# A change to a kernel

A Trainium2 kernel in Tile. Each change is traced through the code before it is run; then its result is given, and at the end why.

## The inputs

From the reference program:

~~~python
kernel_name = 'mk_gnn_resnorm_d4_gnn_r8_887f20'
~~~

The reference program's inputs, by name, type and shape:

~~~text
x: float32 [1250, 1024]
src: int32 [21250]
dst: int32 [21250]
L0_gnn_qmask: float32 [50, 60, 2]
L0_gnn_W1: float32 [1024, 512]
L0_gnn_b1: float32 [512]
L0_gnn_gate_w: float32 [4, 1024, 1]
L0_gnn_gate_b: float32 [4, 1]
L1_gnn_W_self0: float32 [1024, 1024]
L1_gnn_W_neigh0: float32 [1024, 1024]
L1_gnn_b0: float32 [1024]
L1_gnn_W_self1: float32 [1024, 1024]
L1_gnn_W_neigh1: float32 [1024, 1024]
L1_gnn_b1: float32 [1024]
L2_gnn_W: float32 [1024, 1024]
L2_gnn_a: float32 [1, 2048]
L3_gnn_W: float32 [1024, 1024]
L3_gnn_b: float32 [1024]
~~~

## The kernel

This version passes the check below. Parts that the changes do not touch are left out, as marked.

~~~python
import math
from contextlib import ExitStack
import concourse.bass as bass
import concourse.tile as tile
from concourse import mybir
F32 = mybir.dt.float32
F16 = mybir.dt.float16
BF16 = mybir.dt.bfloat16
I32 = mybir.dt.int32
U8 = mybir.dt.uint8
AF = mybir.ActivationFunctionType
OP = mybir.AluOpType
AX = mybir.AxisListType
PSUM = bass.MemoryType.PSUM
DRAM = bass.MemoryType.DRAM
P = 128
N = 1250
D = 1024
H = 512
E = 21250
EB = 125
NB = 170
NT = 10
KD = 8
NK = 4
SZ = [min(P, N - P * i) for i in range(NT)]
OFF = [P * i for i in range(NT)]
CH = [(0, 384, 0, 3), (384, 384, 3, 6), (768, 482, 6, 10)]
FW = 209
SUB = 64
GA = (0, 260)
GB = (260, 520)
HALF = [(0, 5, 0, 640), (5, 10, 640, 610)]
EG = [(0, 4, 0, 512, 2), (4, 8, 512, 512, 2), (8, 10, 1024, 226, 4)]
HC = [(0, 342), (342, 342), (684, 341)]
EPS = 1e-5
BG0, BG1, BG2, BG3, BG4, BG5, BG6 = 20, 3, 3, 1, 8, 1000, 1
class Scales:
    def __init__(self, split):
        p = (lambda e: 2.0 ** e) if split else (lambda e: 1.0)
        self.x = p(8)
        self.w = p(10)
        self.g = p(8)
        self.m = p(8)
        self.n = p(10)
        self.h = p(7)
        self.y = p(7)
        self.h2 = p(8)
        self.e = p(9)
        self.z = p(7)
class Net:
    def __init__(self, tc, a, split):
        self.tc, self.nc, self.a, self.split = tc, tc.nc, a, split
        self.s = Scales(split)
        self.parts = (0, 1) if split else (0,)
        self.nflag = 0
    def pair(self, pool, shape, tag, name):
        if self.split:
            return pool.tile([P, 2] + shape, F16, tag=tag, name=name)
        return pool.tile([P, 1] + shape, F32, tag=tag, name=name)
    def terms(self, lf, rf):
        if not self.split:
            return [(lf(0), rf(0))]
        return [(lf(0), rf(0)), (lf(0), rf(1)), (lf(1), rf(0))]
    def product(self, ps, terms, first=True, last=True):
        n = len(terms)
        for t, (l, r) in enumerate(terms):
            self.nc.tensor.matmul(ps, l, r, start=(first and t == 0), stop=(last and t == n - 1))
    def flag(self, sz):
        if not self.split:
            return None
        c = self.nflag
        self.nflag += 1
        assert c < self.FL.shape[1]
        return self.FL[:sz, c:c + 1]
    def cut(self, dst, src, scale, sz, watch=False, act_scale=None):
        nc = self.nc
        if not self.split:
            nc.vector.tensor_scalar(dst(0), src, scale, None, op0=OP.mult)
            return
        if isinstance(scale, float):
            nc.scalar.activation(dst(0), src, AF.Copy, scale=scale)
        else:
            nc.scalar.activation(dst(0), src, AF.Identity, scale=scale)
        nc.vector.scalar_tensor_tensor(dst(1), src, scale, dst(0), op0=OP.mult, op1=OP.subtract,
                                       accum_out=self.flag(sz) if watch else None)
    def setup(self, ctx):
        nc, tc = self.nc, self.tc
        self.cp = ctx.enter_context(tc.tile_pool(name="cp", bufs=1))
        self.pp = ctx.enter_context(tc.tile_pool(name="pp", bufs=6, space=PSUM))
        self.dp = ctx.enter_context(tc.tile_pool(name="dp", bufs=1, space=DRAM))
        cp = self.cp
        self.identf = cp.tile([P, P], F32, name="identf")
        jp = cp.tile([P, P], I32, name="jp")
        nc.gpsimd.iota(jp, pattern=[[1, P]], base=0, channel_multiplier=-1)
        nc.vector.tensor_scalar(self.identf, jp, 0.0, None, op0=OP.is_equal)
        self.ident = self.identf
        if self.split:
            self.ident = cp.tile([P, P], F16, name="ident")
            nc.vector.tensor_copy(self.ident, self.identf)
        self.epsc = cp.tile([P, 1], F32, name="epsc")
        nc.vector.memset(self.epsc, EPS)
        self.gb = cp.tile([P, NK], F32, name="gb")
        nc.sync.dma_start(self.gb, bass.AP(tensor=self.a["gate_b"].tensor, offset=0, ap=[[0, P], [1, NK]]))
        self.b0 = cp.tile([P, KD], F32, name="b0")
        nc.sync.dma_start(self.b0, self.a["b0"].rearrange("(m p) -> p m", p=P))
        if self.s.h != 1.0:
            nc.vector.tensor_scalar(self.b0, self.b0, self.s.h, None, op0=OP.mult)
        self.deg = cp.tile([P, NT], F32, name="deg")
        nc.vector.memset(self.deg, 1.0)
        self.al = cp.tile([P, NT], F32, name="al")
        self.ar = cp.tile([P, NT], F32, name="ar")
        nc.vector.memset(self.al, 0.0)
        nc.vector.memset(self.ar, 0.0)
        self.vars = cp.tile([P, 3, NT], F32, name="vars")
        nc.vector.memset(self.vars, 1.0)
        if self.split:
            self.FL = cp.tile([P, 128], F32, name="FL")
            nc.vector.memset(self.FL, 0.0)
        fc = F16 if self.split else F32
        self.Cd = self.dp.tile([N, N], fc, name="Cd")
        self.CTd = self.dp.tile([N, N], fc, name="CTd")
        self.RAd = self.dp.tile([N, H], F32, name="RAd")
        self.X1d = self.dp.tile([N, D], F32, name="X1d")
        self.X2d = self.dp.tile([N, D], F32, name="X2d")
        self.X3d = self.dp.tile([N, D], F32, name="X3d")
        self.ctp = ctx.enter_context(tc.tile_pool(name="ctp", bufs=1 if self.split else 2))
        self.rowp = ctx.enter_context(tc.tile_pool(name="rowp", bufs=2))
    def ps(self, name="ps"):
        return self.pp.tile([P, 512], F32, tag="ps", name=name)
    def tp(self, shape, dt, name="tp"):
        return self.pp.tile(shape, dt, tag="tp", name=name, bufs=2)
    def row(self, cols, name):
        nc = self.nc
        t = self.rowp.tile([P, N], F32, tag="row", name=name)
        for i0 in range(0, NT, 4):
            i1 = min(NT, i0 + 4)
            ps = self.tp([P, 512], F32, "prow")
            for i in range(i0, i1):
                nc.tensor.transpose(ps[:, (i - i0) * P:(i - i0) * P + SZ[i]],
                                    cols[i].to_broadcast([SZ[i], P]), self.identf[:SZ[i], :SZ[i]])
            e = min(N, i1 * P)
            nc.vector.tensor_copy(t[:, i0 * P:e], ps[:, :e - i0 * P])
        return t
    def load_b(self, name, n, tag="row"):
        t = self.rowp.tile([P, n], F32, tag=tag, name=name)
        ap = self.a[name]
        self.nc.sync.dma_start(t, bass.AP(tensor=ap.tensor, offset=ap.offset, ap=[[0, P], [1, n]]))
        return t
    def edges(self, bp):
        nc = self.nc
        ei = bp.tile([EB, 2, NB], I32, name="ei")
        nc.sync.dma_start(ei[:, 1], self.a["dst"])
        nc.sync.dma_start(ei[:, 0], self.a["src"])
        self.ef = bp.tile([EB, 2, NB], F32, name="ef")
        nc.vector.tensor_copy(self.ef, ei)
        w = FW + 1 if self.split else NT * P
        self.iota = bp.tile([P, w], F16, name="iota")
        nc.gpsimd.iota(self.iota, pattern=[[1, w]], base=0, channel_multiplier=0,
                       allow_small_or_imprecise_dtypes=True)
    def counts_banded(self, bp):
        nc, tc = self.nc, self.tc
        self.edges(bp)
        src, dst = self.ef[:, 0], self.ef[:, 1]
        r = bp.tile([EB, NB], F32, name="er")
        v = bp.tile([EB, NB], F32, name="ev")
        g = bp.tile([EB, NB], F32, name="eg")
        nc.vector.tensor_copy(r, src)
        nc.vector.memset(v, 1.0)
        for f in range(1, 6):
            nc.vector.tensor_scalar(g, src, float(FW * f), None, op0=OP.is_ge)
            nc.vector.scalar_tensor_tensor(r, g, -float(FW), r, op0=OP.mult, op1=OP.add)
            nc.vector.scalar_tensor_tensor(v, g, 16.0 ** f - 16.0 ** (f - 1), v, op0=OP.mult, op1=OP.add)
        over = bp.tile([P, 1], F32, name="over")
        nc.vector.memset(over, -(2.0 ** 24 - 1) * 2.0 ** 20)
        self.degs = self.cp.tile([P, 2, NT], F32, name="degs")
        nc.vector.memset(self.degs, 0.5)
        bands = []
        for n0 in range(0, N, SUB):
            n1 = min(N, n0 + SUB)
            lo, hi = ((n * E / N, 4.75 * math.sqrt(2e4 * n / N * (1 - n / N))) for n in (n0, n1))
            bands.append((n0, n1, max(0, math.floor((lo[0] - lo[1]) / EB)),
                          min(NB, math.ceil((hi[0] + hi[1]) / EB))))
        width = max(hi - lo for _, _, lo, hi in bands)
        iota2 = bp.tile([EB, width, SUB], F16, name="iota2")
        nc.gpsimd.iota(iota2, pattern=[[0, width], [1, SUB]], base=0, channel_multiplier=0,
                       allow_small_or_imprecise_dtypes=True)
        self.CT = self.ctp.tile([P, NT, N], F16, tag="ct", name="CT")
        S, targets, rows = {}, {}, {}
        def prepare(u):
            if u >= len(bands):
                return
            n0, n1, lo, hi = bands[u]
            nb, w = hi - lo, n1 - n0
            dsh = bp.tile([EB, width], F32, tag="dsh", name="dsh", bufs=2)
            nc.vector.tensor_scalar(dsh[:, :nb], dst[:, lo:hi], -float(n0), None, op0=OP.add)
            drep = bp.tile([EB, width, SUB], F16, tag="drep", name="drep", bufs=2)
            nc.scalar.activation(drep[:, :nb], dsh[:, :nb, None].to_broadcast([EB, nb, SUB]), AF.Copy)
            t = bp.tile([EB, width, SUB], BF16, tag="W", name="W", bufs=3)
            nc.vector.tensor_tensor(t[:, :nb], drep[:, :nb], iota2[:, :nb], op=OP.is_equal)
            targets[u] = t
# ... lines 202 to 204 left out
        def build(i):
            sz = SZ[i]
            ps = self.ps("psC")
            for u in range(per * i, min(per * (i + 1), len(bands))):
# ... lines 209 to 211 left out
                for b in range(lo, hi):
                    if b not in S:
                        S[b] = bp.tile([EB, FW], BF16, tag="S", name="S", bufs=14)
                        nc.vector.tensor_scalar(S[b], self.iota[:EB, :FW], r[:, b:b + 1], v[:, b:b + 1],
                                                op0=OP.is_equal, op1=OP.mult)
                        yield
                    nc.tensor.matmul(ps[r0:r1, :FW], t[:, b - lo, :r1 - r0], S[b], start=(b == lo),
                                     stop=(b == hi - 1))
                prepare(u + per)
            v32 = bp.tile([P, FW], I32, name="v32", tag="v32", bufs=2)
            nib = bp.tile([P, 2, FW], I32, name="nib", tag="nib", bufs=2)
            c16 = bp.tile([P, 6 * FW], F16, name="c16", tag="c16", bufs=2)
            nc.scalar.activation(v32[:sz], ps[:sz, :FW], AF.Copy)
            nc.scalar.activation(nib[:sz, 0].bitcast(F32), ps[:sz, :FW], AF.Relu, bias=over[:sz], scale=2.0 ** 20,
                                 accum_out=self.flag(sz))
            nc.vector.tensor_scalar(nib[:sz, 0], v32[:sz], 0x0F0F0F, None, op0=OP.bitwise_and)
# ... lines 228 to 235 left out
        def turn(i):
            sz, c16 = SZ[i], rows.pop(i)
            for j0, j1 in ((0, 8), (8, 10)):
                t = self.tp([P, 8, P], F16, "tpC")
                for j in range(j0, j1):
                    nc.tensor.transpose(t[:SZ[j], j - j0, :sz], c16[:sz, OFF[j]:OFF[j] + SZ[j]],
                                        self.ident[:sz, :sz])
                full = [j for j in range(j0, j1) if SZ[j] == P]
                nc.scalar.activation(self.CT[:, full[0]:full[-1] + 1, OFF[i]:OFF[i] + sz],
                                     t[:, :len(full), :sz], AF.Copy)
                if j1 == NT:
                    nc.scalar.activation(self.CT[:SZ[9], 9, OFF[i]:OFF[i] + sz], t[:SZ[9], 9 - j0, :sz],
                                         AF.Copy)
        return build, turn
    def counts_general(self, bp):
        nc = self.nc
        self.edges(bp)
        src, dst = self.ef[:, 0], self.ef[:, 1]
        cs = [(0, 418), (418, 416), (834, 416)]
        for i in range(NT):
            ps = [self.ps(f"psC{c}") for c in range(3)]
            for b in range(NB):
                s = bp.tile([EB, N], BF16, tag="S", name="S", bufs=3)
                w = bp.tile([EB, P], BF16, tag="W", name="W", bufs=3)
                nc.vector.tensor_scalar(s, self.iota[:EB, :N], src[:, b:b + 1], None, op0=OP.is_equal)
                nc.vector.tensor_scalar(w[:, :SZ[i]], self.iota[:EB, OFF[i]:OFF[i] + SZ[i]], dst[:, b:b + 1],
                                        None, op0=OP.is_equal)
                for c, (o, n) in enumerate(cs):
                    nc.tensor.matmul(ps[c][:SZ[i], :n], w[:, :SZ[i]], s[:, o:o + n], start=(b == 0),
                                     stop=(b == NB - 1))
            cr = bp.tile([P, N], F32, tag="cr", name="cr", bufs=2)
            for c, (o, n) in enumerate(cs):
                nc.vector.tensor_copy(cr[:SZ[i], o:o + n], ps[c][:SZ[i], :n])
            nc.vector.reduce_sum(self.deg[:SZ[i], i:i + 1], cr[:SZ[i]], axis=AX.X)
            nc.sync.dma_start(self.Cd[OFF[i]:OFF[i] + SZ[i], :], cr[:SZ[i]])
            for j in range(NT):
                t = self.tp([P, P], F32, "tpC")
                nc.tensor.transpose(t[:SZ[j], :SZ[i]], cr[:SZ[i], OFF[j]:OFF[j] + SZ[j]],
                                    self.identf[:SZ[i], :SZ[i]])
                ct = bp.tile([P, P], F32, tag="ctt", name="ctt", bufs=3)
                nc.vector.tensor_copy(ct[:SZ[j], :SZ[i]], t[:SZ[j], :SZ[i]])
                nc.sync.dma_start(self.CTd[OFF[j]:OFF[j] + SZ[j], OFF[i]:OFF[i] + SZ[i]], ct[:SZ[j], :SZ[i]])
    def ct(self, j):
        if self.split:
            return self.CT[:SZ[j], j]
        t = self.ctp.tile([P, N], F32, tag="ct", name="ctj")
        self.nc.sync.dma_start(t[:SZ[j]], self.CTd[OFF[j]:OFF[j] + SZ[j], :])
        return t[:SZ[j]]
    def ct3(self, j):
        t = self.ct(j)
        if not self.split:
            self.nc.vector.tensor_add(t[:, OFF[j]:OFF[j] + SZ[j]], t[:, OFF[j]:OFF[j] + SZ[j]],
                                      self.identf[:SZ[j], :SZ[j]])
        return t
    def c(self, d):
        if self.split:
            return self.C[:SZ[d], d]
        t = self.ctp.tile([P, N], F32, tag="ct", name="cd")
        self.nc.sync.dma_start(t[:SZ[d]], self.Cd[OFF[d]:OFF[d] + SZ[d], :])
        return t[:SZ[d]]
    def load_counts(self, d, name, plus=False):
        nc = self.nc
        t = self.ctp.tile([P, NT, N], F16, tag="ct", name=name)
        for j in range(NT):
            nc.sync.dma_start(t[:SZ[j], j], d[OFF[j]:OFF[j] + SZ[j], :])
        if plus:
            for j in range(NT):
                nc.vector.tensor_add(t[:SZ[j], j, OFF[j]:OFF[j] + SZ[j]], t[:SZ[j], j, OFF[j]:OFF[j] + SZ[j]],
                                     self.ident[:SZ[j], :SZ[j]])
        return t
    def refine(self, y, d, pool, name):
        nc = self.nc
        t = pool.tile(list(y.shape), F32, name=name, tag=name)
        nc.vector.tensor_mul(t, y, y)
        nc.vector.tensor_mul(t, t, d)
        nc.vector.tensor_scalar(t, t, -0.5, 1.5, op0=OP.mult, op1=OP.add)
        nc.vector.tensor_mul(y, y, t)
    def degrees(self):
# ... lines 314 to 316 left out
        d1 = cp.tile([P, NT], F32, name="d1")
        nc.vector.tensor_scalar(d1, self.deg, 1.0, None, op0=OP.max)
        self.dinv1 = cp.tile([P, NT], F32, name="dinv1")
        nc.vector.reciprocal(self.dinv1, d1)
        dis = cp.tile([P, NT], F32, name="dis")
        nc.scalar.activation(dis, self.dinv1, AF.Sqrt)
        self.refine(dis, d1, cp, "nr")
        d3 = cp.tile([P, NT], F32, name="d3")
        nc.vector.tensor_scalar(d3, self.deg, 1.0, None, op0=OP.add)
        i3 = cp.tile([P, NT], F32, name="i3")
        nc.vector.reciprocal(i3, d3)
        self.dinv3 = cp.tile([P, NT], F32, name="dinv3")
        nc.scalar.activation(self.dinv3, i3, AF.Sqrt)
        self.refine(self.dinv3, d3, cp, "nr")
        def scaled(x, f, name):
            t = cp.tile([P, NT], F32, name=name)
            nc.vector.tensor_scalar(t, x, f, None, op0=OP.mult)
            return t
        self.disg = scaled(dis, s.g, "disg")
# ... lines 336 to 339 left out
    def norm(self, r, sz, pool, stat=None):
        nc = self.nc
        st = pool.tile([P, 2, 6], F32, tag="st", name="st", bufs=2)
        for c in range(2):
            nc.vector.bn_stats(st[:sz, c], r[:sz, c * 512:(c + 1) * 512])
        mean, y = self.moments(st, sz, pool, stat)
        nc.vector.tensor_scalar(r[:sz], r[:sz], mean, y, op0=OP.subtract, op1=OP.mult)
    def moments(self, st, sz, pool, stat):
        nc = self.nc
        mv = pool.tile([P, 2], F32, tag="mv", name="mv", bufs=2)
        nc.vector.bn_aggr(mv[:sz], st[:sz].rearrange("p a b -> p (a b)"))
        if stat is not None and self.split:
            nc.gpsimd.tensor_copy(stat[:sz], mv[:sz, 1:2])
        q = pool.tile([P, 4], F32, tag="q", name="q", bufs=2)
        v, sd, y, t = (q[:sz, c:c + 1] for c in range(4))
        nc.scalar.activation(sd, mv[:sz, 1:2], AF.Sqrt, bias=self.epsc[:sz])
        nc.vector.tensor_scalar(v, mv[:sz, 1:2], EPS, None, op0=OP.add)
        nc.vector.reciprocal(y, sd)
        nc.vector.scalar_tensor_tensor(t, y, v, y, op0=OP.mult, op1=OP.mult)
        nc.vector.tensor_scalar(t, t, -0.5, 1.5, op0=OP.mult, op1=OP.add)
        nc.vector.tensor_mul(y, y, t)
        return mv[:sz, 0:1], y
    def transposed(self, src, i, dst):
        nc, sz = self.nc, SZ[i]
        nb = 8 if self.split else 4
        for p in self.parts:
            for m0 in range(0, KD, nb):
                t = self.tp([P, nb, P], F16 if self.split else F32, "tpX")
                for m in range(nb):
                    nc.tensor.transpose(t[:, m, :sz], src[:sz, p, (m0 + m) * P:(m0 + m + 1) * P],
                                        self.ident[:sz, :sz])
                nc.vector.tensor_copy(dst(p, m0, m0 + nb), t[:, :, :sz])
    def weight_rows(self, name, k, pool, tag, watch=True):
        nc = self.nc
        st = self.rp.tile([P, D], F32, tag="r", name="wst")
        nc.sync.dma_start(st, self.a[name][k * P:(k + 1) * P, :])
        w = self.pair(pool, [D], tag, f"w_{name}")
        self.cut(lambda p: w[:, p], st, self.s.w, P, watch=watch)
        return w
    def weight_cols(self, name, m, pool, tag):
        nc = self.nc
        st = self.rp.tile([P, KD, P], F32, tag="r", name="wst")
        nc.sync.dma_start(st, self.a[name][:, m * P:(m + 1) * P].rearrange("(k p) n -> p k n", p=P))
        w = self.pair(pool, [KD, P], tag, f"w_{name}")
        self.cut(lambda p: w[:, p].rearrange("p k n -> p (k n)"), st.rearrange("p k n -> p (k n)"), self.s.w, P,
                 watch=True)
        return w
    def layer0(self, ctx):
        nc, tc, s, a = self.nc, self.tc, self.s, self.a
        left, right = ExitStack(), ExitStack()
        bp = ExitStack()
        cb = left.enter_context(tc.tile_pool(name="cb", bufs=1))
        gp = right.enter_context(tc.tile_pool(name="gp", bufs=NT, side="right"))
        mp = [right.enter_context(tc.tile_pool(name="mp0", bufs=NT, side="right"))]
# ... lines 394 to 398 left out
        bp = bp_ctx.enter_context(tc.tile_pool(name="bp", bufs=1, side="right"))
        self.staged = 0
        def stage(shape, name):
            self.staged += 1
            if self.staged % 7 < 4:
                return bp.tile(shape, F32, name=name, tag="st", bufs=4)
            return mp[0].tile(shape, F32, name=name, tag="mt", bufs=3)
        xT = {(h, k): self.pair(bp, [640], f"xT{h}{k}", "xTp") for h in range(2) for k in range(KD)}
        W1U = self.pair(bp, [KD, 8 + H], "W1U", "W1U")
        V = bp.tile([P, 4, 8], F32, name="V")
        bS = bp.tile([P, 8 + H], F32, name="bS")
        b1c = bp.tile([P, 4], F32, name="b1c")
        us = bp.tile([P, 72], F32, name="us")
        nc.scalar.dma_start(V, a["V"].rearrange("(t p) v -> p t v", p=P))
        nc.scalar.dma_start(bS[:, 8:], bass.AP(tensor=a["b1h"].tensor, offset=0, ap=[[0, P], [1, H]]))
        nc.scalar.dma_start(b1c, a["b1h"].rearrange("(t p) -> p t", p=P))
        def load_w1(k):
            ws = stage([P, H], "w1")
            nc.sync.dma_start(ws, a["W1"][k * P:(k + 1) * P, :])
            return lambda: self.cut(lambda p: W1U[:, p, k, 8:], ws, s.w, P)
        def load_x(h, k):
            _, _, c0, w = HALF[h]
            st = stage([P, 640], "xs")
            nc.sync.dma_start(st[:, :w], a["xT"][k * P:(k + 1) * P, c0:c0 + w])
            return lambda: self.cut(lambda p: xT[h, k][:, p, :w], st[:, :w], s.x, P)
        def loads():
            todo = [(load_w1, (k,)) for k in range(KD)] + [(load_x, (h, k)) for h in range(2) for k in range(KD)]
            ready = []
            for f, args in todo:
                if len(ready) == 7:
                    yield ready.pop(0)
                ready.append(f(*args))
            yield from ready
        w1t = {}
        for c in range(2):
            for t in range(4):
                w1t[c, t] = mp[0].tile([P, 512], F32, name="w1t", tag="M0")
                nc.sync.dma_start(w1t[c, t], a["W1T"][t * P:(t + 1) * P, c * 512:(c + 1) * 512])
        def gate_rows():
            ut = [mp[0].tile([8, 512], F32, name="ut", tag="mt", bufs=3) for c in range(2)]
            ub = mp[0].tile([8, 1], F32, name="ub", tag="qb", bufs=2 * NT)
            for c in range(2):
                ps = self.ps("put")
                for t in range(4):
                    nc.tensor.matmul(ps[:8], V[:, t], w1t[c, t], start=(t == 0), stop=(t == 3))
                nc.scalar.activation(ut[c], ps[:8], AF.Copy)
            ps = self.ps("pub")
            for t in range(4):
                nc.tensor.matmul(ps[:8, :1], V[:, t], b1c[:, t:t + 1], start=(t == 0), stop=(t == 3))
            nc.scalar.activation(ub, ps[:8, :1], AF.Copy)
            pu = self.ps("pu")
            for k in range(KD):
                nc.tensor.transpose(pu[:, k * 8:k * 8 + 8], ut[k // 4][:, (k % 4) * P:(k % 4 + 1) * P],
                                    self.identf[:8, :8])
            nc.tensor.transpose(pu[:, 64:72], ub.to_broadcast([8, P]), self.identf[:8, :8])
            nc.vector.tensor_copy(us, pu[:, :72])
            nc.vector.tensor_copy(bS[:, :8], us[:, 64:72])
            if self.split:
                self.cut(lambda p: W1U[:, p, :, :8], us[:, :64].rearrange("p (k v) -> p k v", v=8), s.w, P)
            else:
                nc.vector.tensor_copy(W1U[:, 0, :, :8], us[:, :64].rearrange("p (k v) -> p k v", v=8))
        G = [gp.tile([P, 8 + H], F32, tag="G", name="G") for _ in range(NT)]
        Gp = {}
        def project(c0, c1, tiles):
            late = None
            for i in tiles:
                ps = self.ps("psx")
                sz, o = SZ[i], ps[:SZ[i], :c1 - c0]
                h = i // 5
                q = OFF[i] - HALF[h][2]
                for k in range(KD):
                    self.product(o, self.terms(lambda p: xT[h, k][:, p, q:q + sz], lambda p: W1U[:, p, k, c0:c1]),
                                 k == 0, k == KD - 1)
                    if k == 2 and late:
                        late()
                    yield
                late = lambda i=i, sz=sz, o=o: nc.vector.scalar_tensor_tensor(
                    G[i][:sz, c0:c1], o, 1.0 / (s.x * s.w), bS[:sz, c0:c1], op0=OP.mult, op1=OP.add)
            late()
        def split_g(part):
            c0, c1 = (GA, GB)[part]
            for i in range(NT):
                t = self.pair(self.gp2 if part else gp, [c1 - c0], f"Gp{part}", f"Gp{part}")
                self.cut(lambda p: t[:SZ[i], p], G[i][:SZ[i], c0:c1], self.disg[:SZ[i], i:i + 1], SZ[i])
                Gp[part, i] = t
        def gates(k):
            row = self.row([G[i][:SZ[i], k:k + 1] for i in range(NT)], "prow")
            qb = []
            for j in range(NT):
                q = mp[0].tile([P, 1], F32, tag="qb", name="qb", bufs=2 * NT)
                nc.vector.tensor_add(q[:SZ[j]], G[j][:SZ[j], 4 + k:5 + k], self.gb[:SZ[j], k:k + 1])
                qb.append(q)
            return row, qb
        def matrix(k, h, row, qb):
            _, _, c0, w = HALF[h]
            out = []
            for j in range(NT):
                sz = SZ[j]
                t = mp[0].tile([P, 640], F32, tag="mt", name="mt", bufs=3)
                nc.scalar.activation(t[:sz, :w], row[:sz, c0:c0 + w], AF.Tanh, bias=qb[j][:sz])
                m = self.pair(mp[h], [640], f"M{h}", f"M{h}")
                if self.split:
                    nc.vector.scalar_tensor_tensor(t[:sz, :w], t[:sz, :w], s.m, self.ct(j)[:, c0:c0 + w],
                                                   op0=OP.mult, op1=OP.mult)
                    nc.scalar.activation(m[:sz, 0, :w], t[:sz, :w], AF.Copy)
                    nc.vector.tensor_sub(m[:sz, 1, :w], t[:sz, :w], m[:sz, 0, :w])
                else:
                    nc.vector.tensor_mul(m[:sz, 0, :w], t[:sz, :w], self.ct(j)[:, c0:c0 + w])
                out.append(m)
            return out
        ld = loads()
        first = next(ld)
        if not self.split:
            for i in range(NT):
                nc.gpsimd.dma_start(self.RAd[OFF[i]:OFF[i] + SZ[i], :], a["x"][OFF[i]:OFF[i] + SZ[i], :H])
            gate_rows()
            first()
            for f in ld:
                f()
        else:
            def cuts(n):
                for _ in range(n):
                    f = next(ld, None)
                    if f:
                        f()
                    yield
            def copies():
                for i in range(NT):
                    nc.gpsimd.dma_start(self.RAd[OFF[i]:OFF[i] + SZ[i], :], a["x"][OFF[i]:OFF[i] + SZ[i], :H])
            def background():
                for _ in range(BG0):
                    yield
                first()
                for _ in cuts(7):
                    for _ in range(BG1):
                        yield
                gate_rows()
                for _ in cuts(8):
                    for _ in range(BG2):
                        yield
                pr = project(*GA, range(NT))
                for u, _ in enumerate(pr):
                    if u < 8 * BG3:
                        next(x1)
                    yield
                yield from project(*GB, range(NT))
            x1 = cuts(100)
            bg = background()
            n = 0
            for i in range(NT):
                for u, _ in enumerate(build(i)):
                    if i and u == BG4:
                        turn(i - 1)
                    n += 1
                    for _ in range(1 if n < BG5 else BG6):
                        next(bg, None)
            copies()
            turn(NT - 1)
            for j in range(NT):
                nc.gpsimd.dma_start(self.CTd[OFF[j]:OFF[j] + SZ[j], :], self.CT[:SZ[j], j])
        if not self.split:
            for _ in project(*GA, range(NT)):
                pass
        self.degrees()
        row, qb = gates(0)
        M = [None, None]
        if self.split:
            M[0] = matrix(0, 0, row, qb)
        split_g(0)
        for _ in bg if self.split else project(*GB, range(NT)):
            pass
        for i in range(NT):
            nc.gpsimd.dma_start(self.RAd[OFF[i]:OFF[i] + SZ[i], :], G[i][:SZ[i], 8:], accum_op=OP.add)
        bp_ctx.close()
        left.close()
        self.rp = ctx.enter_context(tc.tile_pool(name="rp", bufs=4))
        self.hlp = ctx.enter_context(tc.tile_pool(name="hlp", bufs=2))
        self.s1 = ctx.enter_context(tc.tile_pool(name="s1", bufs=NT))
        mp.append(right.enter_context(tc.tile_pool(name="mp1", bufs=NT, side="right", reuse_waits="tile")))
        self.gp2 = right.enter_context(tc.tile_pool(name="gp2", bufs=NT, side="right"))
        if not self.split:
            M[0] = matrix(0, 0, row, qb)
        M[1] = matrix(0, 1, row, qb)
# ... lines 582 to 584 left out
        st0 = self.cp.tile([P, NT, 3, 6], F32, name="st0")
        for k in range(NK):
            last = k == NK - 1
            if k == 1:
                for i in range(NT):
                    r = self.rp.tile([P, H], F32, tag="r", name="ra")
                    nc.sync.dma_start(r[:SZ[i]], self.RAd[OFF[i]:OFF[i] + SZ[i], :])
                    nc.vector.bn_stats(st0[:SZ[i], i, 0], r[:SZ[i]])
            if last:
                for i in range(NT):
                    r = self.rp.tile([P, H], F32, tag="r", name="xh")
                    nc.sync.dma_start(r[:SZ[i]], a["x"][OFF[i]:OFF[i] + SZ[i], H:])
                    nc.gpsimd.tensor_add(G[i][:SZ[i], 8:], G[i][:SZ[i], 8:], r[:SZ[i]])
            for part, (c0, c1) in enumerate((GA, GB)):
                if last and part == 0:
                    c0 = 8
                g0 = (GA, GB)[part][0]
                for h in range(2):
                    i0, i1, o0, _ = HALF[h]
# ... lines 604 to 610 left out
                    for i in range(i0, i1):
# ... lines 612 to 620 left out
                        nc.vector.scalar_tensor_tensor(G[i][:sz, c0:c1], o, self.diso[:sz, i:i + 1],
                                                       G[i][:sz, c0:c1], op0=OP.mult, op1=OP.add)
                        if last:
                            nc.vector.bn_stats(st0[:sz, i, 1 + part], G[i][:sz, c0:c1])
                        if last and part:
                            X1.append(self.close0(i, G[i], st0[:, i], b1r))
                    if part and not last:
                        M[h] = matrix(k + 1, h, row, qb)
                if part == 0 and not last:
                    row, qb = gates(k + 1)
                if part == 0 and last:
                    b1r = self.load_b("b1", D)
                    self.degr = self.row([self.dinv1[:SZ[i], i:i + 1] for i in range(NT)], "degr")
                if not last:
                    split_g(part)
        right.close()
        return X1
    def close0(self, i, G, st, b1r):
        nc, s, sz = self.nc, self.s, SZ[i]
        rows = slice(OFF[i], OFF[i] + sz)
        r = self.rp.tile([P, D], F32, tag="r", name="r0")
        nc.sync.dma_start(r[:sz, :H], self.RAd[rows, :])
        mv, y = self.moments(st, sz, self.cp, self.vars[:, 0, i:i + 1])
        nc.vector.tensor_scalar(r[:sz, H:], G[:sz, 8:], mv, y, op0=OP.subtract, op1=OP.mult)
        nc.vector.tensor_scalar(r[:sz, :H], r[:sz, :H], mv, y, op0=OP.subtract, op1=OP.mult)
        x1 = self.slot([D], "X1")
        self.cut(lambda p: x1[:sz, p], r[:sz], s.n, sz)
        nc.gpsimd.tensor_add(r[:sz], r[:sz], b1r[:sz])
        nc.gpsimd.dma_start(self.X1d[rows, :], r[:sz])
        return x1
    def slot(self, shape, name):
        return self.pair(self.s1, shape, "s1", name)
    def layer1a(self, X1):
        nc, tc, s = self.nc, self.tc, self.s
        with tc.tile_pool(name="big", bufs=1, side="right") as big:
            XT = self.pair(big, [KD, N], "XT", "XT")
            ZT = self.pair(big, [KD, N], "ZT", "ZT")
            self.gather_t(X1, self.ct, self.degr, lambda m, c: (lambda p, i0, i1: ZT[:, p, m, i0:i1]), 1)
            for i in range(NT):
                self.transposed(X1[i], i, lambda p, m0, m1: XT[:, p, m0:m1, OFF[i]:OFF[i] + SZ[i]])
            hT = [self.slot([KD, P], "hT") for _ in range(NT)]
            for m in range(KD):
                ws = self.weight_cols("Ws0", m, self.s4, "s4")
                wn = self.weight_cols("Wn0", m, self.s4, "s4")
                for o, w, i0, i1 in CH:
                    ps = self.ps("psh")
                    self.product(ps[:, :w], [t for W, X in ((ws, XT), (wn, ZT)) for k in range(KD)
                                             for t in self.terms(lambda p: W[:, p, k],
                                                                 lambda p: X[:, p, k, o:o + w])])
                    t = self.tmp.tile([P, 512], F32, tag="tmp", name="th")
                    nc.scalar.activation(t[:, :w], ps[:, :w], AF.Relu, bias=self.b0[:, m:m + 1],
                                         scale=s.h / (s.n * s.w))
                    for i in range(i0, i1):
# ... lines 674 to 678 left out
    def gather_t(self, X, ct, row, dst, kind):
        nc = self.nc
        ms = [(0, 1)] + [(m,) for m in range(2, KD)]
        for grp in ms:
            pss = {m: [self.ps(f"psz{c}") for c in range(3)] for m in grp}
            for j in range(NT):
                c_ = ct(j)
                for m in grp:
                    for p in self.parts:
                        for c, (o, w, _, _) in enumerate(CH):
                            nc.tensor.matmul(pss[m][c][:, :w], X[j][:SZ[j], p, m * P:(m + 1) * P], c_[:, o:o + w],
                                             start=(j == 0 and p == 0), stop=(j == NT - 1 and p == self.parts[-1]))
            for m in grp:
                for c, (o, w, i0, i1) in enumerate(CH):
                    t = self.tmp.tile([P, 512], F32, tag="tmp", name="tz")
                    nc.vector.tensor_mul(t[:, :w], pss[m][c][:, :w], row[:, o:o + w])
                    d = dst(m, c)
                    pieces = [(o, o + w)] if kind == 1 else [(OFF[i], OFF[i] + SZ[i]) for i in range(i0, i1)]
                    for b0, b1 in pieces:
                        q = t[:, b0 - o:b1 - o]
                        if self.split:
                            nc.scalar.activation(d(0, b0, b1), q, AF.Copy)
                            nc.vector.tensor_sub(d(1, b0, b1), q, d(0, b0, b1))
                        else:
                            nc.vector.tensor_copy(d(0, b0, b1), q)
    def layer1b(self, hT):
        nc, tc, s = self.nc, self.tc, self.s
        s5 = self.s5
        Wn = [self.weight_rows("Wn1", k, *((self.s4, "s4") if k < 4 else (s5, "s5"))) for k in range(KD)]
        Y = []
        for i in range(NT):
            sz = SZ[i]
            y = self.pair(s5, [D], "s5", "y1")
            for c in range(2):
                ps = self.ps("psy")
                self.product(ps[:sz], [t for k in range(KD) for t in self.terms(
                    lambda p: hT[i][:, p, k, :sz], lambda p: Wn[k][:, p, c * 512:(c + 1) * 512])])
                self.cut(lambda p: y[:sz, p, c * 512:(c + 1) * 512], ps[:sz], s.y / (s.h * s.w), sz)
            Y.append(y)
        UA = self.attention_rows()
        Ws = [self.weight_rows("Ws1", k, s5, "s5") for k in range(KD)]
        XT = []
        pend = None
        for i in range(NT):
            sz = SZ[i]
            rows = slice(OFF[i], OFF[i] + sz)
            r = self.rp.tile([P, D], F32, tag="r", name="r1")
            nc.sync.dma_start(r[:sz], self.X1d[rows, :])
            for c in range(2):
                cs = slice(c * 512, (c + 1) * 512)
# ... lines 729 to 734 left out
                nc.vector.scalar_tensor_tensor(r[:sz, cs], ps[:sz], self.dinvy[:sz, i:i + 1], r[:sz, cs],
                                               op0=OP.mult, op1=OP.add)
            for c in range(2):
                cs = slice(c * 512, (c + 1) * 512)
                ps = self.ps("pss")
                self.product(ps[:sz], [t for k in range(KD) for t in self.terms(
                    lambda p: hT[i][:, p, k, :sz], lambda p: Ws[k][:, p, cs])])
                nc.vector.scalar_tensor_tensor(r[:sz, cs], ps[:sz], 1.0 / (s.h * s.w), r[:sz, cs], op0=OP.mult,
# ... lines 743 to 747 left out
            for u, dst in ((0, self.al), (1, self.ar)):
                junk = self.tmp.tile([P, D], BF16, tag="tmp", name="junk")
# ... lines 750 to 755 left out
    def attention_rows(self):
        nc = self.nc
        a2 = [self.rowp.tile([P, D], F32, tag="row", name=f"a2{u}") for u in range(2)]
        for u in range(2):
            nc.sync.dma_start(a2[u], bass.AP(tensor=self.a["a2"].tensor, offset=u * D, ap=[[0, P], [1, D]]))
        cols = self.cp.tile([P, 2, KD], F32, name="uac")
        for k in range(KD):
            st = self.rp.tile([P, D], F32, tag="r", name="w2st")
            nc.sync.dma_start(st, self.a["W2"][k * P:(k + 1) * P, :])
            for u in range(2):
                junk = self.tmp.tile([P, D], BF16, tag="tmp", name="junk")
                nc.vector.scalar_tensor_tensor(junk, st, 1.0, a2[u], op0=OP.mult, op1=OP.mult,
                                               accum_out=cols[:, u, k:k + 1])
        UA = []
        for u in range(2):
            t = self.rowp.tile([P, D], F32, tag="row", name=f"ua{u}")
# ... lines 772 to 779 left out
    def layer2(self, XT):
        nc, tc, s = self.nc, self.tc, self.s
        s5 = self.s5
        W = [self.weight_rows("W2", k, *((self.s4, "s4") if k < 4 else (s5, "s5"))) for k in range(KD)]
# ... lines 784 to 786 left out
        nar = self.cp.tile([P, 2, NT], F32, name="nar")
        nc.vector.tensor_scalar(nar[:, 0], self.ar, -1.0, None, op0=OP.mult)
        nc.vector.tensor_scalar(nar[:, 1], self.ar, -0.1, None, op0=OP.mult)
        ET = {}
        def weights(g):
            _, _, c0, w, per = EG[g]
            for d in range(NT):
                sz = SZ[d]
                if d % per == 0:
                    t = (s5.tile([P, per, 2, w], F16, tag="s5", name="ET") if self.split else
                         s5.tile([P, per, 1, w], F32, tag="s5", name="ET"))
                ET[g, d] = t[:, d % per]
                e = [self.tmp.tile([P, 512], F32, tag="tmp", name=f"te{u}") for u in range(2)]
# ... lines 800 to 814 left out
        HH = []
# ... lines 816 to 833 left out
        for i in range(NT):
# ... lines 835 to 839 left out
            r = self.rp.tile([P, D], F32, tag="r", name="r2")
            nc.sync.dma_start(r[:sz], self.X2d[rows, :])
            rinv = self.cp.tile([P, 1], F32, tag="rinv", name="rinv", bufs=2)
            for c in (2, 0, 1):
# ... lines 844 to 851 left out
                t = [self.tmp.tile([P, 512], F32, tag="tmp", name=f"tl{u}") for u in range(2)]
# ... lines 853 to 865 left out
    def layer3(self, X3, W3):
# ... lines 867 to 869 left out
        ZT = [self.slot([KD, P], "ZT3") for _ in range(NT)]
        self.gather_t(X3, self.ct3, dr,
                      lambda m, c: (lambda p, b0, b1: ZT[b0 // P][:, p, m, :b1 - b0]), 2)
        for i in range(NT):
            sz = SZ[i]
            rows = slice(OFF[i], OFF[i] + sz)
            r = self.rp.tile([P, D], F32, tag="r", name="r3")
            nc.sync.dma_start(r[:sz], self.X3d[rows, :])
            for c in range(2):
# ... lines 879 to 882 left out
                t = self.tmp.tile([P, 512], F32, tag="tmp", name="to")
# ... lines 884 to 888 left out
    def verdict(self, keep):
        nc, cp = self.nc, self.cp
        nf = self.FL.shape[1]
        K = nf + 3 * NT + 3 * NT
        ck = cp.tile([P, K], F32, name="ck")
# ... lines 894 to 907 left out
        two = cp.tile([P, 2], F32, name="two")
        nc.vector.reduce_sum(two[:, 0:1], ck, axis=AX.X)
        nc.vector.reduce_sum(two[:, 1:2], self.deg, axis=AX.X)
        ones = cp.tile([P, 1], F32, name="ones")
# ... lines 912 to 914 left out
        v = cp.tile([1, 2], F32, name="v2")
# ... lines 916 to 920 left out
    def run(self, keep=None):
        tc = self.tc
        with ExitStack() as ctx:
            self.setup(ctx)
            X1 = self.layer0(ctx)
            self.tmp = ctx.enter_context(tc.tile_pool(name="tmp", bufs=4))
            self.s4 = ctx.enter_context(tc.tile_pool(name="s4", bufs=4))
            hT = self.layer1a(X1)
            self.s5 = ctx.enter_context(tc.tile_pool(name="s5", bufs=20, side="right"))
            XT = self.layer1b(hT)
# ... lines 931 to 934 left out
_IN = ["xT", "x", "src", "dst", "W1", "W1T", "V", "b1h", "gate_b", "Ws0", "Wn0", "b0", "Ws1", "Wn1", "b1", "W2",
       "a2", "W3", "b3"]
def program(tc, a):
    nc = tc.nc
    with tc.tile_pool(name="kp", bufs=1) as kp:
        keep = kp.tile([1, 1], I32, name="keep")
        Net(tc, a, True).run(keep)
        again = nc.values_load(keep[0:1, 0:1], min_val=0, max_val=1)
    with tc.If(again > 0):
        Net(tc, a, False).run()
def kernel(x, src, dst, L0_gnn_qmask, L0_gnn_W1, L0_gnn_b1, L0_gnn_gate_w, L0_gnn_gate_b, L1_gnn_W_self0,
# ... lines 946 to 963 left out
    a = {k: nc.dram_tensor(k, v.shape, mybir.dt.from_np(v.dtype), kind="ExternalInput").ap()
         for k, v in arrays.items()}
    a["out"] = nc.dram_tensor("out", (N, D), F32, kind="ExternalOutput").ap()
# ... lines 967 to 971 left out
~~~

## The check

Each version is built for the chip and then run in the instruction-level simulator with its race detector on. The run must end, and the outputs must be finite and agree with the reference within bounds. A version can fail by a data race, a semaphore race, a deadlock, NaN or inf, wrong values, a read of memory that it has not written, or a refusal by the build. The simulator fills memory that was never written with NaN and refuses most reads of bytes that still belong to an earlier tile. Tile gives a tile its slot at its first write; tiles of one tag take their slots in the order in which the code first writes them, while other ready work may be reordered; a deadlock over slots is found when the kernel is built. The race detector takes semaphore waits and drains, with what follows from them, as order. Queue order serves between TensorE's matmuls and transposes, except in the row-tile case below; on another engine it does not order a compute instruction's write after an earlier compute instruction's read, whatever the distance. It also counts as data races, when nothing orders them, two engines on one PSUM bank and 32-partition quadrant, reads included; two matmuls from different row tiles of one tiling mode into one bank and quadrant; and two Pool instructions in which different Q7 cores both read or both write the same 16 partitions, the cores being counted from each operand's start partition. A wait on an engine's compute instruction covers its earlier compute instructions. Most reads of SBUF or PSUM bytes last written under another tensor's name are refused, padding included.

## Change 1, to the kernel above

~~~diff
--- before.py
+++ after.py
@@ -34,7 +34,7 @@
 EG = [(0, 4, 0, 512, 2), (4, 8, 512, 512, 2), (8, 10, 1024, 226, 4)]
 HC = [(0, 342), (342, 342), (684, 341)]
 EPS = 1e-5
-BG0, BG1, BG2, BG3, BG4, BG5, BG6 = 20, 3, 3, 1, 8, 1000, 1
+BG0, BG1, BG2, BG3, BG4, BG5, BG6 = 4, 3, 3, 4, 8, 1000, 1
 class Scales:
     def __init__(self, split):
         p = (lambda e: 2.0 ** e) if split else (lambda e: 1.0)
@@ -101,9 +101,9 @@
         self.epsc = cp.tile([P, 1], F32, name="epsc")
         nc.vector.memset(self.epsc, EPS)
         self.gb = cp.tile([P, NK], F32, name="gb")
-        nc.sync.dma_start(self.gb, bass.AP(tensor=self.a["gate_b"].tensor, offset=0, ap=[[0, P], [1, NK]]))
+        nc.scalar.dma_start(self.gb, bass.AP(tensor=self.a["gate_b"].tensor, offset=0, ap=[[0, P], [1, NK]]))
         self.b0 = cp.tile([P, KD], F32, name="b0")
-        nc.sync.dma_start(self.b0, self.a["b0"].rearrange("(m p) -> p m", p=P))
+        nc.scalar.dma_start(self.b0, self.a["b0"].rearrange("(m p) -> p m", p=P))
         if self.s.h != 1.0:
             nc.vector.tensor_scalar(self.b0, self.b0, self.s.h, None, op0=OP.mult)
         self.deg = cp.tile([P, NT], F32, name="deg")
@@ -164,13 +164,12 @@
         src, dst = self.ef[:, 0], self.ef[:, 1]
         r = bp.tile([EB, NB], F32, name="er")
         v = bp.tile([EB, NB], F32, name="ev")
-        g = bp.tile([EB, NB], F32, name="eg")
-        nc.vector.tensor_copy(r, src)
-        nc.vector.memset(v, 1.0)
-        for f in range(1, 6):
-            nc.vector.tensor_scalar(g, src, float(FW * f), None, op0=OP.is_ge)
-            nc.vector.scalar_tensor_tensor(r, g, -float(FW), r, op0=OP.mult, op1=OP.add)
-            nc.vector.scalar_tensor_tensor(v, g, 16.0 ** f - 16.0 ** (f - 1), v, op0=OP.mult, op1=OP.add)
+        q = bp.tile([EB, NB], F32, name="eq")
+        mid, big = (FW - 1) // 2, 1.5 * 2.0 ** 23
+        nc.vector.tensor_scalar(q, src, -float(mid), 1.0 / FW, op0=OP.add, op1=OP.mult)
+        nc.vector.tensor_scalar(q, q, big, big, op0=OP.add, op1=OP.subtract)
+        nc.vector.scalar_tensor_tensor(r, q, -float(FW), src, op0=OP.mult, op1=OP.add)
+        nc.vector.tensor_scalar(v.bitcast(I32), q, 2.0 ** 25, 127 * 2.0 ** 23, op0=OP.mult, op1=OP.add)
         over = bp.tile([P, 1], F32, name="over")
         nc.vector.memset(over, -(2.0 ** 24 - 1) * 2.0 ** 20)
         self.degs = self.cp.tile([P, 2, NT], F32, name="degs")
@@ -424,16 +423,19 @@
         def loads():
             todo = [(load_w1, (k,)) for k in range(KD)] + [(load_x, (h, k)) for h in range(2) for k in range(KD)]
             ready = []
-            for f, args in todo:
+            for n, (f, args) in enumerate(todo):
+                if n == 2 * KD:
+                    load_w1t()
                 if len(ready) == 7:
                     yield ready.pop(0)
                 ready.append(f(*args))
             yield from ready
         w1t = {}
-        for c in range(2):
-            for t in range(4):
-                w1t[c, t] = mp[0].tile([P, 512], F32, name="w1t", tag="M0")
-                nc.sync.dma_start(w1t[c, t], a["W1T"][t * P:(t + 1) * P, c * 512:(c + 1) * 512])
+        def load_w1t():
+            for c in range(2):
+                for t in range(4):
+                    w1t[c, t] = mp[0].tile([P, 512], F32, name="w1t", tag="M0")
+                    nc.sync.dma_start(w1t[c, t], a["W1T"][t * P:(t + 1) * P, c * 512:(c + 1) * 512])
         def gate_rows():
             ut = [mp[0].tile([8, 512], F32, name="ut", tag="mt", bufs=3) for c in range(2)]
             ub = mp[0].tile([8, 1], F32, name="ub", tag="qb", bufs=2 * NT)
@@ -441,11 +443,13 @@
                 ps = self.ps("put")
                 for t in range(4):
                     nc.tensor.matmul(ps[:8], V[:, t], w1t[c, t], start=(t == 0), stop=(t == 3))
+                    yield
                 nc.scalar.activation(ut[c], ps[:8], AF.Copy)
             ps = self.ps("pub")
             for t in range(4):
                 nc.tensor.matmul(ps[:8, :1], V[:, t], b1c[:, t:t + 1], start=(t == 0), stop=(t == 3))
             nc.scalar.activation(ub, ps[:8, :1], AF.Copy)
+            yield
             pu = self.ps("pu")
             for k in range(KD):
                 nc.tensor.transpose(pu[:, k * 8:k * 8 + 8], ut[k // 4][:, (k % 4) * P:(k % 4 + 1) * P],
@@ -511,10 +515,11 @@
         if not self.split:
             for i in range(NT):
                 nc.gpsimd.dma_start(self.RAd[OFF[i]:OFF[i] + SZ[i], :], a["x"][OFF[i]:OFF[i] + SZ[i], :H])
-            gate_rows()
             first()
             for f in ld:
                 f()
+            for _ in gate_rows():
+                pass
         else:
             def cuts(n):
                 for _ in range(n):
@@ -532,17 +537,21 @@
                 for _ in cuts(7):
                     for _ in range(BG1):
                         yield
-                gate_rows()
                 for _ in cuts(8):
                     for _ in range(BG2):
                         yield
-                pr = project(*GA, range(NT))
-                for u, _ in enumerate(pr):
-                    if u < 8 * BG3:
-                        next(x1)
+                more = cuts(8)
+                for u, _ in enumerate(project(*GB, range(5))):
+                    if u % BG3 == 0:
+                        next(more, None)
                     yield
-                yield from project(*GB, range(NT))
-            x1 = cuts(100)
+                for _ in gate_rows():
+                    next(more, None)
+                    yield
+                yield from project(*GA, range(NT))
+                half.append(1)
+                yield from project(*GB, range(5, NT))
+            half = []
             bg = background()
             n = 0
             for i in range(NT):
@@ -552,6 +561,8 @@
                     n += 1
                     for _ in range(1 if n < BG5 else BG6):
                         next(bg, None)
+            while not half:
+                next(bg)
             copies()
             turn(NT - 1)
             for j in range(NT):
~~~

### Trace

1. The hunks, in order.
 - BG0 20→4 and BG3 1→4. These only pace `background`.
 - The `gb` and `b0` loads move from the sync queue to the ACT queue. The tiles are the same.
 - `counts_banded`: tile `eg` becomes `eq` (same [EB, NB] F32). `r` and `v` come from a rounding trick, with `v` written as I32.
 - `loads`: `load_w1t()` fires at n == 16. The eight `w1t` tiles (mp0 tag "M0", bufs 10) are therefore loaded later.
 - `gate_rows` becomes a generator with nine yields.
 - Unsplit branch: `gate_rows` runs after all the cuts.
 - `background`: GB for tiles 0-4, then gate rows, GA for all tiles, a `half` flag, then GB for tiles 5-9.
 - `while not half: next(bg)` is added before `copies()`.

2. Queue move. ACT may issue HWDGE transfers, as V, bS and b1c already do. `b0` is then scaled by VectorE, an ordinary tile dependency for which Tile emits the wait. No size changes.

3. Is q the right band? FW = 209, mid = 104.
 - src 0: -104/209 = -0.4976. Adding 12582912 lands in [2^23, 2^24), where fp32 spacing is 1, so the sum is 12582912 and q = 0.
 - src 208: 0.4976 → 0. src 209: 105/209 = 0.5024 → 1.
 - src 1249: 1145/209 = 5.478 → 5. src 1044: 940/209 = 4.4976 → 4. src 1045: 4.502 → 5.
 - The nearest distance to a half is 0.0024, far above the fp32 error. The trick needs the intermediate rounded to fp32; the Trainium skill gives VectorE's compute as FP32 internally.
 - r = src - 209q is an exact small integer in 0..208, equal to what the old loop made.

4. Is v the same weight? q·2^25 + 127·2^23 = (127 + 4q)·2^23.
 - q = 0: 1065353216, the bits of 1.0. q = 5: 147·2^23 = 1233125376, below 2^31.
 - Each value is an eight-bit integer times a power of two, exact in fp32, so the conversion to int32 is exact. The limit at 2^24 for integers does not bite, because the low 23 bits are zero.
 - Exponent 127 + 4q is 2^(4q) = 16^q. The old sum 1 + Σ(16^f - 16^(f-1)) telescopes to the same.
 - `v[:, b:b + 1]` is later read as F32 from the same tile, under the same name, with all [EB, NB] written. The dropped memset leaves no unwritten element.
 - Could an omitted line of `counts_banded` or `build` still name `g`? The printed lines show no such use.

5. Order of loads. The first `next(ld)` loads items 0-6 and stops at n = 7. Call k stops at n = k + 6, having loaded item k + 5.
 - `first` is call 1 and `cuts(7)` takes calls 2-8, so all eight W1 cuts are issued. `cuts(8)` takes calls 9-16, the cuts of x half 0.
 - n = 16 is reached in call 10, so `load_w1t` runs inside that `cuts(8)`, before `gate_rows` reads `w1t`. `load_w1t` is bound before `ld = loads()` starts.
 - Call 17 stops at n = 23; call 18 appends item 23 and starts the tail of seven, ending at call 24. That correct total is 24 cuts.

6. Slots of "st" and "mt". Counts 1, 2, 3, 7 take "st" (4 bufs) and 4, 5, 6 take "mt" (3). Item 8 wants "st" again after item 1's cut was issued, since every f() precedes the next `next(ld)`. That holds through item 24. Do `ut` tiles on "mt" wait on a cut that comes later in code? During GB 0-4 there are 40 yields, and `u % 4 == 0` fires ten times; the eight remaining cuts end at u = 28. All staged tiles have their readers before `ut` is written, so no cycle forms.

7. "M0": eight `w1t` of 2048 bytes in ten slots of 2560. `matrix(0, 0, ...)` needs slots three onward, freed by the put matmuls, which precede it in code because `half` comes after `gate_rows`.

8. Does the early projection read unwritten bytes? GB is columns 260:520 of W1U, inside `W1U[:, p, k, 8:]`, and `bS[:, 8:]` comes from DMA. Tiles 0-4 use xT[0, k], cut in calls 9-16. GA reads columns 0:8 of W1U and bS; `gate_rows` writes both after its last yield, before `yield from project(*GA, range(NT))`. Tiles 5-9 use xT[1, k], finished at u = 28. The write of W1U[..., :8] does not touch the columns GB reads. Each G element is written exactly once: GA for ten tiles, GB for 0-4 and for 5-9.

9. Does the background finish far enough? Yields before GA: 4 + 21 + 24 + 40 + 9 = 98. GA adds 80, so 178 against about 170 build steps (one for each S block). GA would be left short by a few steps, and `gates(0)` and `split_g(0)` would then meet unwritten G. `while not half: next(bg)` closes this: the flag is set only after GA's generator returns, its trailing `late()` included. Can `next(bg)` raise StopIteration? No: 40 yields follow the flag.

10. PSUM. The step that sets `half` also issues one k = 0 matmul of GB tile 5 into a "ps" bank. `turn`, `row` and their transposes use "tp" banks; `matrix` and `split_g` need no "ps" bank in their printed lines. The group stays open in a bank of its own, so no `first_mm` clears it, and `for _ in bg` completes it. During builds the holders are psC, one or two psx, or put/pub/pu one after another: within six. `late` of GB 0-4 runs before `gate_rows` allocates. The interleaved put matmuls own their bank, so the yields between them are harmless.

11. `turn(i - 1)` at u == 8 is untouched, and build's yields do not change. `copies()` precedes the accumulating RAd DMAs in code, and Tile orders both through the DRAM tile. `for _ in bg` still ends before `G[i][:SZ[i], 8:]` is sent and before `bp_ctx.close()`.

12. Unsplit branch: all 24 cuts, `load_w1t` included, then `for _ in gate_rows(): pass`, then GA. Order and slots hold. `half` and `bg` are used only when split.

13. Weighing. No fault was followed to a failure. The riskiest new access is `gates(0)` and `split_g(0)` reading GA columns that the slower background might not have produced; `while not half: next(bg)` closes it. Second is the bit-built `v`, exact by step 4. What remains is unseen lines. The forecast is a pass.

Verdict before the run: it passes the check (chance of passing: 90 in 100).

### Result

The version passed the check.

## Why change 1 passed

A near version read memory that it had not written, or went out of bounds:

~~~text
RuntimeError: Attempt to read data for sbuf tensor G_179 (id: 63) accessed memory that's uninitialized
~~~

From that version to this one:

~~~diff
--- before.py
+++ after.py
@@ -550,5 +550,7 @@
                     yield
                 yield from project(*GA, range(NT))
+                half.append(1)
                 yield from project(*GB, range(5, NT))
+            half = []
             bg = background()
             n = 0
@@ -560,4 +562,6 @@
                     for _ in range(1 if n < BG5 else BG6):
                         next(bg, None)
+            while not half:
+                next(bg)
             copies()
             turn(NT - 1)
~~~

The weak place is reading G before the paced background has written it. `background` now yields 4 + 21 + 24 + 40 + 9 = 98 times before `project(*GA, range(NT))`, which adds 80. The flag falls in the 179th `next(bg)`. `build` yields once per new `S[b]`, about 170 in all if no block is rebuilt (the lines around the loop are left out).

Without the wait, GA would then have stopped after tile 8's last product. The write to G[8] has not been issued: its `late` is made only when the generator resumes and runs at k == 2 of the next tile, and tile 9 has not started. `gates(0)` and `split_g(0)` would read GA columns nobody wrote, since the rest of `bg` is drained only after `split_g(0)`.

`while not half: next(bg)` runs the remaining steps first, and `half.append(1)` is reached only when GA's generator, final `late()` included, has returned. The near version lacks exactly these lines, and its message names an uninitialized `G_179`. The likely reader is `gates(0)`; the message names neither reader nor columns.

In the earlier passing kernel, 20 + 21 + 24 + 80 = 145 yields let GA end inside the builds. The rule comes from the check: a version can fail by a read of memory that it has not written.

On a chip. No chip run of this version is shown, and a pass in the simulator leaves that open.

The trace in hindsight. The forecast was right. Step 9 decided it: 178 yields against about 170 build steps, closed by `while not half: next(bg)`. The near run confirms the shortfall; the 170 itself rested on left-out lines of `build`.

Step 10 is false in "issues one k = 0 matmul of GB tile 5": when split, `terms` returns three pairs, so `product` issues three matmuls. They go to one bank, so the conclusion stands. The other numbers recount correctly.

The pass settles the doubt over left-out uses of `g`. It agrees with the bit-built `v` but does not prove it alone, since `program` can run `Net(tc, a, False)` under `tc.If(again > 0)` and the lines that set `keep` are left out.

To carry over. When work is moved between generators advanced by another loop's steps, count the yields before each result against the steps available before its first reader, deferred writes included. If they fall short, look for an explicit drain before that reader.
